# A change to a kernel

A Trainium2 kernel in raw Bass. Each change is traced through the code before it is run; then its result is given, and at the end why.

## The inputs

The reference program's inputs, by name, type and shape:

~~~text
x: float32 [128, 128, 256]
ctx_1024: float32 [128, 128, 256]
mask_1x1xSxS2_ik0: int32 [1, 1, 128, 128]
g_xattn: float32 [1]
g_ffn: float32 [1]
L0_xattn_Wv: float32 [256, 256]
L0_xattn_bv: float32 [256]
L0_xattn_Wk: float32 [256, 256]
L0_xattn_bk: float32 [256]
L0_xattn_Wq: float32 [256, 256]
L0_xattn_bq: float32 [256]
L0_xattn_Wo: float32 [256, 256]
L0_xattn_bo: float32 [256]
L0_ffn_weight: float32 [256, 256]
L0_ffn_aux_weight1: float32 [256, 256]
L0_ffn_aux_weight2: float32 [256, 256]
L0_ffn_bias: float32 [256]
~~~

## The kernel

This version passes the check below. Parts that the changes do not touch are left out, as marked.

~~~python
from contextlib import ExitStack
import concourse.bass as bass
from concourse import mybir
F32 = mybir.dt.float32
F32R = mybir.dt.float32r
I32 = mybir.dt.int32
ACT = mybir.ActivationFunctionType
ALU = mybir.AluOpType
AX = mybir.AxisListType
P = 128
E = 256
KT = E // P
H = 16
D = E // H
# ... lines 15 to 18 left out
PAIR = 2
TOK = PAIR * P
UNITS = PAIR * GROUPS
# ... lines 22 to 24 left out
def gated_xattn_block(nc, x, ctx, mask, g_xattn, g_ffn, Wv, bv, Wk, bk, Wq, bq, Wo, bo,
                      W1, W2, W3, b_ffn, out):
    N = x.shape[0]
    NP = N // PAIR
    BODY = 4
    x_v = x.rearrange("(p b) s e -> s p b e", b=PAIR)
    ctx_v = ctx.rearrange("(p b) s e -> s p b e", b=PAIR)
    out_v = out.rearrange("(p b) s e -> s p b e", b=PAIR)
    with ExitStack() as stack:
        def sb(name, shape, dt=F32):
            return stack.enter_context(nc.sbuf_tensor(name, shape, dt))
        def psum(name, shape):
            return stack.enter_context(nc.psum_tensor(name, shape, F32))
        def sem(name):
            return stack.enter_context(nc.semaphore(name))
        ident = sb("ident", [P, P])
        mask_i = sb("mask_i", [P, P], I32)
        far = sb("far", [P, P])
# ... lines 43 to 55 stand in the diff
        bo_g = sb("bo_g", [P, E])
# ... lines 57 to 63 stand in the diff
        gates = sb("gates", [P, 2])
        tgates = sb("tgates", [P, 2])
        x_in = [sb(f"x_in{i}", [P, PAIR, E]) for i in range(BODY)]
        ctx_in = [sb(f"ctx_in{i}", [P, PAIR, E]) for i in range(2)]
        xn = sb("xn", [P, PAIR, E])
        xT = sb("xT", [P, 2, KT, TOK], F32R)
        cT = sb("cT", [P, 2, KT, TOK], F32R)
        qT = sb("qT", [P, 2, KT, TOK], F32R)
        kT = sb("kT", [P, 2, KT, TOK], F32R)
# ... lines 73 to 86 stand in the diff
        den = [sb(f"den{i}", [P, G]) for i in range(4)]
        den_r = [sb(f"den_r{i}", [P, G]) for i in range(4)]
        att = [sb(f"att{i}", [P, G, P]) for i in range(2)]
        attT = [sb(f"attT{i}", [P, G, P]) for i in range(2)]
        aT = sb("aT", [P, 2, KT, TOK], F32R)
        ps_s = [psum(f"ps_s{i}", [P, G, P]) for i in range(2)]
        ps_attT = [psum(f"ps_attT{i}", [P, G, P]) for i in range(2)]
        ps_a = psum("ps_a", [P, KT, TOK])
        ps_m = [psum(f"ps_m{i}", [P, 512]) for i in range(3)]
        STEPS = ("v", "cT", "q", "o", "k", "yT", "f", "xT")
        BANK = {name: i % len(ps_m) for i, name in enumerate(STEPS)}
        first_landed = sem("first_landed")
        later_landed = sem("later_landed")
        consts_ready = sem("consts_ready")
        setup_pe = sem("setup_pe")
        setup_act = sem("setup_act")
        setup_dve = sem("setup_dve")
        x_landed = [sem(f"x_landed{i}") for i in range(BODY)]
# ... lines 105 to 125 stand in the diff
            def __init__(self, quot, rem):
                self.quot, self.rem = quot + rem // BODY if rem // BODY else quot, rem % BODY
                self.n = self.quot * BODY + self.rem if self.rem else self.quot * BODY
                self.known = isinstance(self.n, int)
            def times(self, per, plus):
                return self.quot * (BODY * per) + (self.rem * per + plus)
            def lap(self, ring, per):
                return self.quot * (BODY // ring * per) + (self.rem // ring + 1) * per
            def back(self, k):
                return Pair(self.quot, self.rem - k)
            def exists(self):
                return not self.known or 0 <= self.n < NP
        def turns(eng, body):
            for t in range(BODY):
                body(Pair(0, t))
# ... lines 141 to 147 stand in the diff
                eng.wait_ge(semaphore, value)
        def unit(b, u):
            return b.back(-(u // UNITS)), u % UNITS
        BY_ACT = (2, 3, 7)
        BY_DVE = tuple(u for u in range(UNITS) if u not in BY_ACT)
        def copied(b, u):
            for semaphore, units in ((attT_by_act, BY_ACT), (attT_by_dve, BY_DVE)):
# ... lines 155 to 157 left out
        def _(sp):
            def load_weight(dst, src, landed):
                sp.dma_start(dst[:], src.rearrange("(k p) n -> p k n", p=P)).then_inc(landed, 16)
            def load_first():
                for dst, src in ((wk_raw, Wk), (wv_raw, Wv), (wq_raw, Wq)):
                    load_weight(dst, src, first_landed)
                for i, src in enumerate((bq, bk)):
                    sp.dma_start(bqk_raw[:, i, :], src.rearrange("(a n) -> a n", a=1)).then_inc(first_landed, 16)
                sp.dma_start(bv_s[:], bv.rearrange("(k p) -> p k", p=P), allow_slow_non_contiguous=True).then_inc(first_landed, 16)
                for j, src in enumerate((g_xattn, g_ffn)):
                    sp.dma_start(gates[:, j:j + 1], src.rearrange("(a n) -> a n", a=1).to_broadcast([P, 1])).then_inc(first_landed, 16)
                sp.dma_start(mask_i[:], mask[0, 0]).then_inc(first_landed, 16)
            def load_later():
                for dst, src in ((w2_s, W2), (w3_s, W3), (w1_s, W1), (wo_raw, Wo)):
                    load_weight(dst, src, later_landed)
                for dst, src in ((bo_raw, bo), (bf_raw, b_ffn)):
                    sp.dma_start(dst[:], src.rearrange("(a n) -> a n", a=1)).then_inc(later_landed, 16)
            def early(value, most):
                return value if isinstance(value, int) else sp.snap(value, min_val=0, max_val=most)
            def load_x(p):
                n = early(p.n, NP - 1)
                wait(sp, y_ready, p.times(1, -3))
                sp.dma_start(x_in[p.rem][:], x_v[:, bass.ds(n, 1)].rearrange("s p b e -> s (p b) e")).then_inc(x_landed[p.rem], 16)
            def load_ctx(p):
                n = early(p.n, NP - 1)
                wait(sp, cT_done, p.times(1, -1))
                sp.dma_start(ctx_in[p.rem % 2][:], ctx_v[:, bass.ds(n, 1)].rearrange("s p b e -> s (p b) e")).then_inc(ctx_landed[p.rem % 2], 16)
            def spread(p):
                sp.wait_ge(k_ready, p.times(1, 1))
                for h in range(HT):
                    rows = slice(h * D, (h + 1) * D)
                    sp.dma_start(k_blocks[p.rem % 2][rows, :, h, :].bitcast(F32),
                                 kT[rows, :, :, :].rearrange("d a m n -> d (a m) n").bitcast(F32)).then_inc(blocks_landed[p.rem % 2], 16)
                for h in range(HT):
                    rows, other = slice(h * D, (h + 1) * D), (h + HT // 2) % HT * D
                    sp.dma_start(k_blocks[p.rem % 2][other:other + D, 0:KT, h, :].bitcast(F32),
                                 kT[rows, 0, :, :].bitcast(F32)).then_inc(blocks_landed[p.rem % 2], 16)
            def spread_q(p):
                sp.wait_ge(q_ready, p.times(1, 1))
                for odd in range(2):
                    own, other = slice(odd * HALF, (odd + 1) * HALF), slice((1 - odd) * HALF, (2 - odd) * HALF)
                    for part, rows in ((0, own), (1, other)):
                        sp.dma_start(q_parts[p.rem % 2][rows, odd, :, :].bitcast(F32),
                                     qT[own, part, :, :].bitcast(F32)).then_inc(q_landed[p.rem % 2], 16)
# ... lines 202 to 208 stand in the diff
                    load_x(t)
                    load_first()
# ... lines 211 to 216 stand in the diff
                    sp.wait_ge(setup_dve, BF_LOW)
                    sp.dma_start(bf_rows[1:2, :].bitcast(F32), bf_low[:].bitcast(F32)).then_inc(bias_landed, 16)
                if t.back(-2).exists():
                    load_ctx(t.back(-2))
                if t.exists():
                    spread_q(t)
                if t.back(-2).exists():
# ... lines 224 to 241 stand in the diff
                                    pattern=[[-1, P]], channel_multiplier=1).then_inc(consts_ready, 1)
            for i in range(2):
                nc.gpsimd.memset(v_gap[i][:].rearrange("p a b c d -> p (a b c d)"), 0.0).then_inc(consts_ready, 1)
            for i in range(2):
                nc.gpsimd.memset(k_blocks[i][:].rearrange("p a b c -> p (a b c)").bitcast(F32), 0.0).then_inc(consts_ready, 1)
            def rstd_steps(before, first, last):
                vp, r, a, b, nm = (ln_t[:, j, :] for j in range(5))
                moments = stat2[:].rearrange("p a b z -> p (a b) z")
                mean, var = moments[:, :, 0], moments[:, :, 1]
                steps = ((vp, var, c_eps[:], ALU.add), (r, vp, c_minus_half[:], ALU.pow),
                         (a, r, r, ALU.mult), (b, a, vp, ALU.mult), (a, b, c_minus_half[:], ALU.mult),
                         (b, a, c_three_halves[:], ALU.add), (r, r, b, ALU.mult),
                         (a, mean, r, ALU.mult), (nm, c_zero[:], a, ALU.subtract))
                assert len(steps) == RSTD
                for i in range(first, last):
                    nc.gpsimd.tensor_tensor(*steps[i]).then_inc(pool_step, 1)
                    pool.wait_ge(pool_step, before + i + 1)
            def normalise(which, dst, src, ready, i):
                j = which * PAIR + i
                nc.gpsimd.tensor_scalar(dst[:, i, :], src[:, i, :], ln_t[:, 1, j:j + 1], ln_t[:, 4, j:j + 1],
                                        ALU.mult, ALU.add).then_inc(ready, 1)
            RSTD = 9
            def weigh(b, u):
                pool.wait_ge(den_ready, b.times(UNITS, u + 1))
                wait(pool, attT_done, b.times(UNITS, u - 1))
# ... lines 267 to 273 stand in the diff
                    pool.wait_ge(stat1_ready, 1)
                    rstd_steps(0, 0, RSTD)
# ... lines 276 to 305 stand in the diff
            read_by = {"xT": (xT_ready, -1), "v": (v_ready, 0), "q": (q_ready, 0), "o": (y_ready, 2), "f": (th_ready, 3),
                       "cT": (cT_ready, -1), "yT": (yT_ready, 3), "k": (k_ready, -1)}
            def bank_of(name, t):
                k, turn, bank = STEPS.index(name), t, BANK[name]
                while True:
                    k -= 1
                    if k < 0:
                        k, turn = len(STEPS) - 1, turn.back(1)
                    if turn.known and turn.n < -1:
                        return ps_m[bank]
                    semaphore, lag = read_by[STEPS[k]]
                    if BANK[STEPS[k]] == bank and turn.back(lag).exists():
                        pe.wait_ge(semaphore, turn.back(lag).times(1, 1))
                        return ps_m[bank]
            def transposes(dst, src):
                for k in range(KT):
                    for b in range(PAIR):
# ... lines 323 to 340 stand in the diff
                                                start=(n == 0 and bias is None), stop=(n == len(terms) - 1))
                return last
            def setup(stage):
                turned, product = ps_attT[0][:].rearrange("p a b -> p (a b)"), ps_attT[1][:].rearrange("p a b -> p (a b)")
                def transpose_w(w):
                    for k in range(KT):
                        for j in range(KT):
                            last = nc.tensor.transpose(turned[:, j * E + k * P:j * E + (k + 1) * P], w[:, k, j * P:(j + 1) * P], ident[:])
                    last.then_inc(setup_pe, 1)
                def multiply(rhs):
                    for m in range(KT):
                        for k in range(KT):
                            last = nc.tensor.matmul(product[:, m * E:(m + 1) * E], wT_s[:, k, m * P:(m + 1) * P], rhs[:, k, :],
                                                    start=(k == 0), stop=(k == KT - 1))
                    last.then_inc(setup_pe, 1)
                if stage == 0:
                    pe.wait_ge(later_landed, LATER)
                    transpose_w(w2_s)
                if stage == 1:
                    pe.wait_ge(setup_dve, W2_T)
                    multiply(w3_s)
                if stage == 2:
                    pe.wait_ge(setup_dve, W23)
                    transpose_w(w1_s)
                if stage == 3:
                    pe.wait_ge(setup_dve, W1_T)
                    multiply(w23_s)
                if stage == 4:
                    o = ps_a[:, 0, :]
                    nc.tensor.matmul(o, ones_row[:], bo_raw[:], start=True, stop=False)
                    for k in range(KT):
                        last = nc.tensor.matmul(o, bv_wide[:, k, :], wo_raw[:, k, :], start=False, stop=(k == KT - 1))
                    last.then_inc(setup_pe, 1)
            def scores(b, u):
                n, m, odd = u // GROUPS, u % GROUPS // 2, u % 2
                if u == 0:
                    pe.wait_ge(q_landed[b.rem % 2], b.lap(2, 16 * 4))
                    pe.wait_ge(blocks_landed[b.rem % 2], b.lap(2, 16 * 2 * HT))
                wait(pe, negs_ready, b.times(UNITS, u - 1))
                for part in range(2):
                    last = nc.tensor.matmul(ps_s[u % 2][:], q_parts[b.rem % 2][:, odd, m, n * P:(n + 1) * P],
                                            k_blocks[b.rem % 2][:, part * KT + m, odd * G:(odd + 1) * G, n * P:(n + 1) * P],
                                            start=(part == 0), stop=(part == 1))
                last.then_inc(s_done, 1)
            def transpose_weights(b, u):
                pe.wait_ge(att_ready, b.times(UNITS, u + 1))
                before = unit(b, u - 2)
# ... lines 388 to 392 left out
            def weigh_values(b, u):
                n, m, odd = u // GROUPS, u % GROUPS // 2, u % 2
                if u == 0:
                    pe.wait_ge(v_ready, b.times(1, 1))
                    wait(pe, aT_ready, b.times(1, 0))
                pe.wait_ge(*copied(b, u))
                for j in range(G):
                    v = v_gap[b.rem % 2][:, n, m * G + j, odd:odd + 2, :].rearrange("p a d -> p (a d)")
                    last = nc.tensor.matmul(ps_a[j * SLOT:(j + 1) * SLOT, m, n * P:(n + 1) * P], v, attT[u % 2][:, j, :],
                                            start=(odd == 0), stop=(odd == 1), tile_position=(0, j * SLOT))
                last.then_inc(pv_done, 1)
            def body(t):
                nxt, b, c, d = t.back(-1), t.back(1), t.back(2), t.back(3)
                def ahead(u):
                    pair, unit_ahead = unit(b, u + 3)
                    if pair.exists():
                        scores(pair, unit_ahead)
                def attend(u):
                    pair, unit_before = unit(b, u - 1)
# ... lines 412 to 415 left out
                    if t.known and t.n == 0:
                        setup(u)
                def step(name, pair, ready, count, work, done):
                    if pair.exists():
                        dst = bank_of(name, t)
                        pe.wait_ge(ready, count)
                        work(dst).then_inc(done, 1)
                def pair_of(src):
                    return lambda dst: transposes(dst, [src[:, i, :] for i in range(PAIR)])
                if t.known and t.n == 0:
# ... lines 426 to 440 stand in the diff
                ahead(0)
                step("v", t, cT_ready, t.times(1, 1), lambda dst: project(dst, cT, wv_s), v_done)
# ... lines 443 to 458 stand in the diff
                attend(4)
                ahead(5)
                attend(5)
                ahead(6)
                step("f", d, yT_ready, d.times(1, 1), lambda dst: project(dst, yT, wf_s, bf_rows), f_done)
                attend(6)
                ahead(7)
                step("xT", nxt, xn_ready, nxt.times(PAIR, PAIR), pair_of(xn), xT_done)
                attend(7)
            turns(pe, body)
        @block.scalar
        def _(act):
            act.wait_ge(first_landed, FIRST)
# ... lines 472 to 487 stand in the diff
                for j in range(G):
                    last = nc.scalar.activation(probs[u % 4][:, j, :], negs[u % 2][:, j, :], ACT.Exp, scale=-1.0,
                                                bias=neg_max[u % 2][:, j:j + 1], accum_out=den[u % 4][:, j:j + 1])
                last.then_inc(probs_ready, 1)
            def copy_weights(b, u):
                act.wait_ge(attT_done, b.times(UNITS, u + 1))
                wait(act, pv_done, b.times(UNITS, u - 1))
                nc.scalar.activation(flat(attT[u % 2]), flat(ps_attT[u % 2]), ACT.Copy).then_inc(attT_by_act, 1)
            def high_of_ctx(p):
                high(cT, ps_m[BANK["cT"]], cT_done, p.times(1, 1), v_done, p.times(1, 0), cT_high)
# ... lines 498 to 515 stand in the diff
                    if u == 1 and c.exists():
                        high(aT, ps_a, pv_done, c.times(UNITS, UNITS), o_done, c.times(1, 0), aT_high)
                    if unit(b, u - 1)[0].exists() and (u - 1) % UNITS in BY_ACT:
                        copy_weights(*unit(b, u - 1))
                    if u == 2 and t.exists():
                        high_of_q(t)
                    if u == 7 and d.exists():
                        act.wait_ge(f_done, d.times(1, 1))
                        wait(act, res_ready, d.times(1, 0))
                        nc.scalar.activation(flat(th), ps_m[BANK["f"]][:], ACT.Tanh).then_inc(th_ready, 1)
                    if unit(b, u + 2)[0].exists():
                        expo(*unit(b, u + 2))
                    if u == 0 and t.exists():
                        act.wait_ge(v_done, t.times(1, 1))
                        wait(act, pv_done, t.times(UNITS, -UNITS))
                        nc.scalar.activation(v_gap[t.rem % 2][:, :, :, 0:3:2, :].rearrange("p b a z d -> p (b a) z d"),
                                             ps_m[BANK["v"]][:].rearrange("p (a z d) -> p a z d", z=2, d=D), ACT.Copy).then_inc(v_ready, 1)
                    if u == 1 and nxt.exists():
                        high_of_ctx(nxt)
                    if u == 4 and nxt.exists():
                        high_of_k(nxt)
                    if u == 4 and d.exists():
                        high(yT, ps_m[BANK["yT"]], yT_done, d.times(1, 1), f_done, d.times(1, 0), yT_high)
                    if u == 7 and nxt.exists():
                        high_of_x(nxt)
            turns(act, body)
        @block.vector
        def _(dve):
            def flat(a):
                return a.rearrange("p k n -> p (k n)")
            def setup_first():
                dve.wait_ge(first_landed, FIRST)
                def sort(dst, src, odd):
                    return (dst.rearrange("p k (m z f) -> p (k m) z f", m=KT, z=2)[:, :, odd, :].rearrange("p a (j d) -> p a j d", d=D),
                            src.rearrange("p k (m j z d) -> p (k m) j z d", m=KT, z=2, d=D)[:, :, :, odd, :])
                for odd in range(2):
                    nc.vector.tensor_copy(*sort(bqk_sorted[:, 1:2, :], bqk_raw[:, 1:2, :], odd))
                    last = nc.vector.tensor_scalar(*sort(bqk_sorted[:, 0:1, :], bqk_raw[:, 0:1, :], odd), -float(D) ** -0.5, None, ALU.mult)
                    nc.vector.tensor_copy(*sort(wk_sorted[:], wk_raw[:], odd))
# ... lines 555 to 565 stand in the diff
                last.then_inc(setup_dve, 1)
# ... lines 567 to 582 stand in the diff
                weights = ((wo_s, wo_g), (wf_s, w123_s))
                if stage == 0:
                    dve.wait_ge(setup_dve, OUT_BIAS)
                    nc.vector.tensor_copy(bf_rows[0:1, :], bf_raw[:])
                    for dst, src in weights:
                        last = nc.vector.tensor_copy(flat(dst[:, 0]), flat(src[:]))
                    last.then_inc(setup_dve, 1)
                if stage == 1:
                    dve.wait_ge(setup_dve, LATER_HIGH)
                    nc.vector.tensor_tensor(bf_low[:], bf_raw[:], bf_rows[0:1, :], ALU.subtract).then_inc(setup_dve, 1)
                    for dst, src in weights:
                        last = nc.vector.tensor_tensor(flat(dst[:, 1]), flat(src[:]), flat(dst[:, 0]), ALU.subtract)
                    last.then_inc(setup_dve, 1)
            def maxima(b, u):
                for j in range(G):
                    last = nc.vector.tensor_tensor_reduce(out=negs[u % 2][:, j, :], in0=ps_s[u % 2][:, j, :], in1=far[:], scale=1.0,
                                                          scalar=2 * FAR, op0=ALU.add, op1=ALU.min, accum_out=neg_max[u % 2][:, j:j + 1])
                last.then_inc(negs_ready, 1)
            def reciprocals(b, u):
                dve.wait_ge(probs_ready, b.times(UNITS, u + 1))
                nc.vector.reciprocal(den_r[u % 4][:], den[u % 4][:]).then_inc(den_ready, 1)
            def copy_weights(b, u):
# ... lines 605 to 625 stand in the diff
                for i in range(PAIR):
                    last = nc.vector.bn_stats(stat6[:, which, i, :], src[:, i, :])
                last.then_inc(dve_step, 1)
            def moments(which, ready):
                for i in range(PAIR):
                    last = nc.vector.bn_aggr(stat2[:, which, i, :], stat6[:, which, i, :])
                last.then_inc(ready, 1)
            def stats_of_x(p):
                dve.wait_ge(x_landed[p.rem], p.lap(BODY, 16))
                wait(dve, xn_ready, p.times(PAIR, 0))
# ... lines 636 to 659 stand in the diff
                    if summed[0].exists():
                        reciprocals(*summed)
                    if x_taken:
# ... lines 663 to 697 stand in the diff
                        setup_later(u - 3)
            turns(dve, body)
_INS = ["x", "ctx_1024", "mask_1x1xSxS2_ik0", "g_xattn", "g_ffn", "L0_xattn_Wv", "L0_xattn_bv", "L0_xattn_Wk",
        "L0_xattn_bk", "L0_xattn_Wq", "L0_xattn_bq", "L0_xattn_Wo", "L0_xattn_bo", "L0_ffn_weight",
        "L0_ffn_aux_weight1", "L0_ffn_aux_weight2", "L0_ffn_bias"]
# ... lines 703 to 717 left out
~~~

## The check

Each version is built for the chip and then run in the instruction-level simulator with its race detector on. The run must end, and the outputs must be finite and agree with the reference within bounds. A version can fail by a data race, a semaphore race, a deadlock, NaN or inf, wrong values, a read of memory that it has not written, or a refusal by the build. The simulator fills memory that was never written with NaN and refuses most reads of bytes that still belong to an earlier tile. The race detector takes semaphore waits and drains, with what follows from them, as order. Queue order serves between TensorE's matmuls and transposes, except in the row-tile case below; on another engine it does not order a compute instruction's write after an earlier compute instruction's read, whatever the distance. It also counts as data races, when nothing orders them, two engines on one PSUM bank and 32-partition quadrant, reads included; two matmuls from different row tiles of one tiling mode into one bank and quadrant; and two Pool instructions in which different Q7 cores both read or both write the same 16 partitions, the cores being counted from each operand's start partition. A wait on an engine's compute instruction covers its earlier compute instructions. Most reads of SBUF or PSUM bytes last written under another tensor's name are refused, padding included.

## Change 1, to the kernel above

~~~diff
--- before.py
+++ after.py
@@ -43,13 +43,10 @@
         wq_raw, wk_raw, wv_raw = (sb(n, [P, KT, E]) for n in ("wq_raw", "wk_raw", "wv_raw"))
         wq_s, wk_s, wv_s, wo_s, wf_s = (sb(n, [P, 2, KT, E], F32R) for n in ("wq_s", "wk_s", "wv_s", "wo_s", "wf_s"))
         wo_raw, w1_s, w2_s, w3_s = (sb(n, [P, KT, E]) for n in ("wo_raw", "w1_s", "w2_s", "w3_s"))
-        wo_g = sb("wo_g", [P, KT, E])
         wq_neg, wk_sorted = sb("wq_neg", [P, KT, E]), sb("wk_sorted", [P, KT, E])
         bqk_raw, bqk_sorted = sb("bqk_raw", [1, 2, E]), sb("bqk_sorted", [1, 2, E])
-        bqk = sb("bqk", [P, 2, KT])
-        wT_s = sb("wT_s", [P, KT, E])
-        w23_s = sb("w23_s", [P, KT, E])
-        w123_s = sb("w123_s", [P, KT, E])
+        bqk_low = sb("bqk_low", [1, 2, E], F32R)
+        bqk_rows = sb("bqk_rows", [P, 2, E], F32R)
         bv_s = sb("bv_s", [P, KT])
         bo_raw = sb("bo_raw", [1, E])
         bv_wide = sb("bv_wide", [P, KT, P])
@@ -57,7 +54,7 @@
         bf_raw = sb("bf_raw", [1, E])
         bf_low = sb("bf_low", [1, E], F32R)
         bf_rows = sb("bf_rows", [P, E], F32R)
-        ones_sq = sb("ones_sq", [P, P], F32R)
+        ones_wide = sb("ones_wide", [P, TOK], F32R)
         c_zero, c_eps, c_minus_half, c_three_halves = (sb(n, [P, 2 * PAIR]) for n in (
             "c_zero", "c_eps", "c_minus_half", "c_three_halves"))
         ones_row = sb("ones_row", [1, P])
@@ -73,14 +70,15 @@
         q_parts = [sb(f"q_parts{i}", [P, 2, KT, TOK], F32R) for i in range(2)]
         k_blocks = [sb(f"k_blocks{i}", [P, 2 * KT, HT, TOK], F32R) for i in range(2)]
         v_gap = [sb(f"v_gap{i}", [P, PAIR, H // 2, 3, D]) for i in range(2)]
-        y = [sb(f"y{i}", [P, PAIR, E]) for i in range(2)]
+        y = [sb(f"y{i}", [P, PAIR, E]) for i in range(4)]
         yn = sb("yn", [P, PAIR, E])
         yT = sb("yT", [P, 2, KT, TOK], F32R)
         th = sb("th", [P, PAIR, E])
-        res = [sb(f"res{i}", [P, PAIR, E]) for i in range(2)]
+        th_gated = sb("th_gated", [P, PAIR, E])
         stat6 = sb("stat6", [P, 2, PAIR, 6])
         stat2 = sb("stat2", [P, 2, PAIR, 2])
         ln_t = sb("ln_t", [P, 5, 2 * PAIR])
+        wo_g, wT_s, w23_s, w123_s = th_gated, y[1], y[2], y[3]
         negs = [sb(f"negs{i}", [P, G, P]) for i in range(2)]
         neg_max = [sb(f"neg_max{i}", [P, G]) for i in range(2)]
         probs = [sb(f"probs{i}", [P, G, P]) for i in range(4)]
@@ -105,21 +103,21 @@
         ctx_landed = [sem(f"ctx_landed{i}") for i in range(2)]
         q_landed = [sem(f"q_landed{i}") for i in range(2)]
         blocks_landed = [sem(f"blocks_landed{i}") for i in range(2)]
-        out_stored = [sem(f"out_stored{i}") for i in range(2)]
+        out_stored = [sem(f"out_stored{i}") for i in range(4)]
         (stat1_ready, xn_ready, xT_done, xT_high, xT_ready, cT_done, cT_high, cT_ready, k_done,
          k_high, k_ready, q_done, q_high, q_ready, v_done, v_ready, s_done, negs_ready, probs_ready,
          den_ready, att_ready, attT_done, attT_by_act, attT_by_dve, pv_done, aT_high, aT_ready,
          o_done, y_ready, stat2_ready, yn_ready, yT_done, yT_high, yT_ready, f_done, th_ready,
-         res_ready, dve_step, pool_step, scores_seen, x_biased, bias_landed) = (sem(n) for n in (
+         res_ready, dve_step, pool_step, scores_seen, x_biased, gated, bias_landed) = (sem(n) for n in (
              "stat1_ready", "xn_ready", "xT_done", "xT_high", "xT_ready", "cT_done", "cT_high",
              "cT_ready", "k_done", "k_high", "k_ready", "q_done", "q_high", "q_ready", "v_done",
              "v_ready", "s_done", "negs_ready", "probs_ready", "den_ready", "att_ready",
              "attT_done", "attT_by_act", "attT_by_dve", "pv_done", "aT_high", "aT_ready", "o_done",
              "y_ready", "stat2_ready", "yn_ready", "yT_done", "yT_high", "yT_ready", "f_done",
-             "th_ready", "res_ready", "dve_step", "pool_step", "scores_seen", "x_biased", "bias_landed"))
+             "th_ready", "res_ready", "dve_step", "pool_step", "scores_seen", "x_biased", "gated", "bias_landed"))
         CONSTS = 7
         FIRST, LATER = 16 * 9, 16 * 6
-        (SORTED, SETUP_HIGH, SETUP_LOW, SETUP_Q, BIAS_QK, W2_T, W23, W1_T, W123, OUT_BIAS, LATER_HIGH, BF_LOW,
+        (SORTED, SETUP_HIGH, BQK_LOW, SETUP_LOW, SETUP_Q, W2_T, W23, W1_T, W123, OUT_BIAS, LATER_HIGH, BF_LOW,
          LATER_LOW) = range(1, 14)
         block = stack.enter_context(nc.Block())
         class Pair:
@@ -141,7 +139,7 @@
             with eng.Fori(1, NP // BODY - 1) as i:
                 for r in range(BODY):
                     body(Pair(i, r))
-            for t in range(NP - BODY, NP + 3):
+            for t in range(NP - BODY, NP + 4):
                 body(Pair(t // BODY, t % BODY))
         def wait(eng, semaphore, value):
             if not isinstance(value, int) or value > 0:
@@ -202,7 +200,7 @@
             def store(p):
                 n, written = early(p.n, NP - 1), early(p.times(1, 1), NP)
                 sp.wait_ge(res_ready, written)
-                sp.dma_start(out_v[:, bass.ds(n, 1)].rearrange("s p b e -> s (p b) e"), res[p.rem % 2][:]).then_inc(out_stored[p.rem % 2], 16)
+                sp.dma_start(out_v[:, bass.ds(n, 1)].rearrange("s p b e -> s (p b) e"), y[p.rem][:]).then_inc(out_stored[p.rem], 16)
             def body(t):
                 if t.known and t.n == 0:
                     load_ctx(t)
@@ -211,6 +209,8 @@
                     load_ctx(t.back(-1))
                     load_x(t.back(-1))
                     load_later()
+                    sp.wait_ge(setup_dve, BQK_LOW)
+                    sp.dma_start(bqk_rows[1:2, :, :].bitcast(F32), bqk_low[:].bitcast(F32)).then_inc(bias_landed, 16)
                     sp.wait_ge(consts_ready, CONSTS)
                     spread(t)
                 if t.known and t.n == 1:
@@ -224,18 +224,19 @@
                     load_x(t.back(-2))
                 if t.back(-1).exists():
                     spread(t.back(-1))
-                if t.back(3).exists():
-                    store(t.back(3))
+                if t.back(4).exists():
+                    store(t.back(4))
             turns(sp, body)
             for o in out_stored:
-                sp.wait_ge(o, 16 * (NP // 2))
+                sp.wait_ge(o, 16 * (NP // 4))
         @block.gpsimd
         def _(pool):
             nc.gpsimd.memset(ident[:], 0.0).then_inc(consts_ready, 1)
             for tile, value in ((c_zero, 0.0), (c_eps, EPS), (c_minus_half, -0.5), (c_three_halves, 1.5)):
                 nc.gpsimd.memset(tile[:], value)
             nc.gpsimd.memset(ones_row[:], 1.0)
-            nc.gpsimd.memset(ones_sq[:].bitcast(F32), 1.0)
+            nc.gpsimd.memset(ones_wide[:].bitcast(F32), 1.0)
+            nc.gpsimd.memset(bqk_rows[:].rearrange("p a b -> p (a b)").bitcast(F32), 0.0)
             nc.gpsimd.memset(bf_rows[:].bitcast(F32), 0.0).then_inc(consts_ready, 1)
             pool.wait_ge(consts_ready, 2)
             nc.gpsimd.affine_select(out=ident[:], in_=ident[:], compare_op=ALU.not_equal, fill=1.0, base=0,
@@ -267,7 +268,7 @@
                 nc.gpsimd.tensor_tensor(att[u % 2][:], probs[u % 4][:], den_r[u % 4][:].unsqueeze(2).to_broadcast([P, G, P]),
                                         ALU.mult).then_inc(att_ready, 1)
             def body(t):
-                nxt, b, c = t.back(-1), t.back(1), t.back(2)
+                nxt, b, d, e = t.back(-1), t.back(1), t.back(3), t.back(4)
                 before = t.times(RSTD, RSTD)
                 if t.known and t.n == 0:
                     pool.wait_ge(x_landed[0], 16)
@@ -276,30 +277,38 @@
                     for i in range(PAIR):
                         normalise(0, xn, x_in[0], xn_ready, i)
                 for u in range(UNITS):
-                    if u == 4 and (nxt.exists() or c.exists()):
+                    if unit(b, u + 1)[0].exists():
+                        weigh(*unit(b, u + 1))
+                    if u == 0 and (nxt.exists() or d.exists()):
                         if nxt.exists():
                             wait(pool, xT_done, nxt.times(1, 0))
                             pool.wait_ge(x_landed[nxt.rem], nxt.lap(BODY, 16))
                             pool.wait_ge(stat1_ready, nxt.times(1, 1))
-                        if c.exists():
-                            wait(pool, yT_done, c.times(1, 0))
-                            pool.wait_ge(y_ready, c.times(1, 1))
-                            pool.wait_ge(stat2_ready, c.times(1, 1))
+                        if d.exists():
+                            wait(pool, yT_done, d.times(1, 0))
+                            pool.wait_ge(y_ready, d.times(1, 1))
+                            pool.wait_ge(stat2_ready, d.times(1, 1))
                         rstd_steps(before, 0, 5)
-                    if u == 5 and (nxt.exists() or c.exists()):
+                    if u == 1 and (nxt.exists() or d.exists()):
                         rstd_steps(before, 5, RSTD)
-                    if u == 1 and b.exists():
+                    for i in range(PAIR):
+                        if u == 2 and d.exists():
+                            normalise(1, yn, y[d.rem], yn_ready, i)
+                        if u == 3 and nxt.exists():
+                            normalise(0, xn, x_in[nxt.rem], xn_ready, i)
+                    if u == 4 and e.exists():
+                        pool.wait_ge(th_ready, e.times(1, 1))
+                        nc.gpsimd.tensor_tensor(th_gated[:].rearrange("p b e -> p (b e)"), th[:].rearrange("p b e -> p (b e)"),
+                                                tgates[:, 1:2].to_broadcast([P, PAIR * E]), ALU.mult).then_inc(gated, 1)
+                    if u == 5 and b.exists():
                         if b.known and b.n == 0:
                             pool.wait_ge(setup_dve, OUT_BIAS)
                         nc.gpsimd.tensor_tensor(x_in[b.rem][:], x_in[b.rem][:], bo_g[:].unsqueeze(1).to_broadcast([P, PAIR, E]),
                                                 ALU.add).then_inc(x_biased, 1)
-                    for i in range(PAIR):
-                        if u == 7 and c.exists():
-                            normalise(1, yn, y[c.rem % 2], yn_ready, i)
-                        if u == 6 and nxt.exists():
-                            normalise(0, xn, x_in[nxt.rem], xn_ready, i)
-                    if unit(b, u + 1)[0].exists():
-                        weigh(*unit(b, u + 1))
+                    if u == 6 and e.exists():
+                        pool.wait_ge(gated, e.times(1, 1))
+                        nc.gpsimd.tensor_tensor(y[e.rem][:].rearrange("p b e -> p (b e)"), th_gated[:].rearrange("p b e -> p (b e)"),
+                                                y[e.rem][:].rearrange("p b e -> p (b e)"), ALU.add).then_inc(res_ready, 1)
             turns(pool, body)
         @block.tensor
         def _(pe):
@@ -323,18 +332,19 @@
                         last = nc.tensor.transpose(dst[:, k * TOK + b * P:k * TOK + (b + 1) * P], src[b][:, k * P:(k + 1) * P], ident[:])
                 return last
             PARTS = ((0, 0), (0, 1), (1, 0))
-            def project_T(dst, w, src):
+            def project_T(dst, w, src, bias):
                 for m in range(KT):
+                    nc.tensor.matmul(dst[:, m * TOK:(m + 1) * TOK], bias[:, m * P:(m + 1) * P], ones_wide[:], start=True, stop=False)
                     terms = [(k, a, b) for k in range(KT) for a, b in PARTS]
                     for n, (k, a, b) in enumerate(terms):
                         last = nc.tensor.matmul(dst[:, m * TOK:(m + 1) * TOK], w[:, a, k, m * P:(m + 1) * P], src[:, b, k, :],
-                                                start=(n == 0), stop=(n == len(terms) - 1))
+                                                start=False, stop=(n == len(terms) - 1))
                 return last
             def project(dst, src, w, bias=None):
                 for i in range(PAIR):
                     o = dst[:, i * E:(i + 1) * E]
                     if bias is not None:
-                        nc.tensor.matmul(o, ones_sq[:], bias[:], start=True, stop=False)
+                        nc.tensor.matmul(o, ones_wide[:, 0:P], bias[:], start=True, stop=False)
                     terms = [(k, a, b) for k in range(KT) for a, b in PARTS]
                     for n, (k, a, b) in enumerate(terms):
                         last = nc.tensor.matmul(o, src[:, a, k, i * P:(i + 1) * P], w[:, b, k, :],
@@ -426,15 +436,10 @@
                     pe.wait_ge(consts_ready, 3)
                     pe.wait_ge(ctx_landed[0], 16)
                     pair_of(ctx_in[0])(ps_m[BANK["cT"]]).then_inc(cT_done, 1)
-                    pe.wait_ge(setup_dve, SORTED)
-                    for i in range(2):
-                        for m in range(KT):
-                            last = nc.tensor.matmul(ps_a[:, 0, i * KT + m:i * KT + m + 1], bqk_sorted[:, i, m * P:(m + 1) * P],
-                                                    ones_row[:, 0:1], start=True, stop=True)
-                    last.then_inc(setup_pe, 1)
+                    pe.wait_ge(bias_landed, 16)
                     pe.wait_ge(cT_ready, 1)
                     pe.wait_ge(setup_dve, SETUP_Q)
-                    project_T(ps_m[BANK["k"]], wk_s, cT).then_inc(k_done, 1)
+                    project_T(ps_m[BANK["k"]], wk_s, cT, bqk_rows[:, 1, :]).then_inc(k_done, 1)
                     pe.wait_ge(k_ready, 1)
                     pe.wait_ge(xn_ready, PAIR)
                     pair_of(xn)(ps_m[BANK["xT"]]).then_inc(xT_done, 1)
@@ -443,16 +448,16 @@
                 attend(0)
                 ahead(1)
                 step("cT", nxt, ctx_landed[nxt.rem % 2], nxt.lap(2, 16), pair_of(ctx_in[nxt.rem % 2]), cT_done)
-                step("q", t, xT_ready, t.times(1, 1), lambda dst: project_T(dst, wq_s, xT), q_done)
+                step("q", t, xT_ready, t.times(1, 1), lambda dst: project_T(dst, wq_s, xT, bqk_rows[:, 0, :]), q_done)
                 attend(1)
                 ahead(2)
                 if t.known and t.n == 2:
                     pe.wait_ge(setup_dve, LATER_LOW)
-                    pe.wait_ge(bias_landed, 16)
+                    pe.wait_ge(bias_landed, 32)
                 step("o", c, aT_ready, c.times(1, 1), lambda dst: project(dst, aT, wo_s), o_done)
                 attend(2)
                 ahead(3)
-                step("k", nxt, cT_ready, nxt.times(1, 1), lambda dst: project_T(dst, wk_s, cT), k_done)
+                step("k", nxt, cT_ready, nxt.times(1, 1), lambda dst: project_T(dst, wk_s, cT, bqk_rows[:, 1, :]), k_done)
                 attend(3)
                 ahead(4)
                 step("yT", d, yn_ready, d.times(PAIR, PAIR), pair_of(yn), yT_done)
@@ -472,16 +477,11 @@
             nc.scalar.activation(tgates[:], gates[:], ACT.Tanh).then_inc(setup_act, 1)
             def flat(a):
                 return a[:].rearrange("p a b -> p (a b)")
-            def high(dst, src, done, count, free, freed, ready, bias=None):
+            def high(dst, src, done, count, free, freed, ready):
                 act.wait_ge(done, count)
                 wait(act, free, freed)
                 src = src[:] if len(src.shape) == 2 else flat(src)
-                if bias is None:
-                    last = nc.scalar.activation(dst[:, 0].rearrange("p k n -> p (k n)"), src, ACT.Copy)
-                else:
-                    for m in range(KT):
-                        last = nc.scalar.activation(dst[:, 0, m, :], src[:, m * TOK:(m + 1) * TOK], ACT.Identity, bias=bias[:, m:m + 1])
-                last.then_inc(ready, 1)
+                nc.scalar.activation(dst[:, 0].rearrange("p k n -> p (k n)"), src, ACT.Copy).then_inc(ready, 1)
             def expo(b, u):
                 act.wait_ge(negs_ready, b.times(UNITS, u + 1))
                 wait(act, att_ready, b.times(UNITS, u - 3))
@@ -498,18 +498,17 @@
             def high_of_k(p):
                 if not p.known or p.n > 0:
                     act.wait_ge(blocks_landed[(p.rem - 1) % 2], p.back(1).lap(2, 16 * 2 * HT))
-                high(kT, ps_m[BANK["k"]], k_done, p.times(1, 1), cT_ready, p.times(1, 0), k_high, bqk[:, 1, :])
+                high(kT, ps_m[BANK["k"]], k_done, p.times(1, 1), cT_ready, p.times(1, 0), k_high)
             def high_of_q(p):
                 if not p.known or p.n > 0:
                     act.wait_ge(q_landed[(p.rem - 1) % 2], p.back(1).lap(2, 16 * 4))
-                high(qT, ps_m[BANK["q"]], q_done, p.times(1, 1), xT_ready, p.times(1, 0), q_high, bqk[:, 0, :])
+                high(qT, ps_m[BANK["q"]], q_done, p.times(1, 1), xT_ready, p.times(1, 0), q_high)
             def high_of_x(p):
                 high(xT, ps_m[BANK["xT"]], xT_done, p.times(1, 1), q_done, p.times(1, 0), xT_high)
             def body(t):
                 nxt, b, c, d = t.back(-1), t.back(1), t.back(2), t.back(3)
                 if t.known and t.n == 0:
                     high_of_ctx(t)
-                    act.wait_ge(setup_dve, BIAS_QK)
                     high_of_k(t)
                     high_of_x(t)
                 for u in range(UNITS):
@@ -555,11 +554,14 @@
                     last = nc.vector.tensor_scalar(*sort(wq_neg[:], wq_raw[:], odd), -float(D) ** -0.5, None, ALU.mult)
                 last.then_inc(setup_dve, 1)
                 dve.wait_ge(setup_dve, SORTED)
+                dve.wait_ge(consts_ready, 2)
+                nc.vector.tensor_copy(bqk_rows[0:1, :, :], bqk_sorted[:])
                 nc.vector.tensor_copy(bv_wide[:], bv_s[:].unsqueeze(2).to_broadcast([P, KT, P]))
                 for dst, src in ((wk_s, wk_sorted), (wv_s, wv_raw)):
                     last = nc.vector.tensor_copy(flat(dst[:, 0]), flat(src[:]))
                 last.then_inc(setup_dve, 1)
                 dve.wait_ge(setup_dve, SETUP_HIGH)
+                nc.vector.tensor_tensor(bqk_low[:], bqk_sorted[:], bqk_rows[0:1, :, :], ALU.subtract).then_inc(setup_dve, 1)
                 nc.vector.tensor_copy(flat(wq_s[:, 0]), flat(wq_neg[:]))
                 for dst, src in ((wk_s, wk_sorted), (wv_s, wv_raw)):
                     last = nc.vector.tensor_tensor(flat(dst[:, 1]), flat(src[:]), flat(dst[:, 0]), ALU.subtract)
@@ -567,16 +569,14 @@
                 dve.wait_ge(setup_dve, SETUP_LOW)
                 nc.vector.tensor_scalar(far[:], mask_i[:], 0, FAR, ALU.is_equal, ALU.mult)
                 nc.vector.tensor_tensor(flat(wq_s[:, 1]), flat(wq_neg[:]), flat(wq_s[:, 0]), ALU.subtract).then_inc(setup_dve, 1)
-                dve.wait_ge(setup_pe, 1)
-                nc.vector.tensor_copy(flat(bqk[:]), ps_a[:, 0, 0:2 * KT]).then_inc(setup_dve, 1)
             def setup_products(stage):
                 if stage < 4:
                     dst, src = ((wT_s, ps_attT[0]), (w23_s, ps_attT[1]), (wT_s, ps_attT[0]), (w123_s, ps_attT[1]))[stage]
-                    dve.wait_ge(setup_pe, stage + 2)
+                    dve.wait_ge(setup_pe, stage + 1)
                     nc.vector.tensor_copy(flat(dst[:]), flat(src[:])).then_inc(setup_dve, 1)
                 if stage == 4:
                     dve.wait_ge(setup_act, 1)
-                    dve.wait_ge(setup_pe, 6)
+                    dve.wait_ge(setup_pe, 5)
                     nc.vector.tensor_scalar(flat(wo_g[:]), flat(wo_raw[:]), tgates[:, 0:1], None, ALU.mult)
                     nc.vector.tensor_scalar(bo_g[:], ps_a[:, 0, :], tgates[:, 0:1], None, ALU.mult).then_inc(setup_dve, 1)
             def setup_later(stage):
@@ -605,21 +605,15 @@
                 dve.wait_ge(attT_done, b.times(UNITS, u + 1))
                 wait(dve, pv_done, b.times(UNITS, u - 1))
                 nc.vector.tensor_copy(flat(attT[u % 2][:]), flat(ps_attT[u % 2][:])).then_inc(attT_by_dve, 1)
-            def low(dst, src, high_ready, count, ready, bias=None):
+            def low(dst, src, high_ready, count, ready):
                 dve.wait_ge(high_ready, count)
                 src = src[:] if len(src.shape) == 2 else flat(src[:])
-                if bias is None:
-                    last = nc.vector.tensor_tensor(flat(dst[:, 1]), src, flat(dst[:, 0]), ALU.subtract)
-                else:
-                    for m in range(KT):
-                        last = nc.vector.scalar_tensor_tensor(dst[:, 1, m, :], src[:, m * TOK:(m + 1) * TOK], bias[:, m:m + 1],
-                                                              dst[:, 0, m, :], ALU.add, ALU.subtract)
-                last.then_inc(ready, 1)
+                nc.vector.tensor_tensor(flat(dst[:, 1]), src, flat(dst[:, 0]), ALU.subtract).then_inc(ready, 1)
             def low_of_ctx(p):
                 low(cT, ps_m[BANK["cT"]], cT_high, p.times(1, 1), cT_ready)
             def low_of_k(p):
                 wait(dve, s_done, p.times(UNITS, -UNITS))
-                low(kT, ps_m[BANK["k"]], k_high, p.times(1, 1), k_ready, bqk[:, 1, :])
+                low(kT, ps_m[BANK["k"]], k_high, p.times(1, 1), k_ready)
             def low_of_x(p):
                 low(xT, ps_m[BANK["xT"]], xT_high, p.times(1, 1), xT_ready)
             def stats(which, src):
@@ -636,24 +630,26 @@
                 stats(0, x_in[p.rem])
             def body(t):
                 nxt, b, c, d = t.back(-1), t.back(1), t.back(2), t.back(3)
-                taken = min(t.n + (t.n > 0), NP) + max(0, t.n - 2) if t.known else t.times(2, -1)
+                first, x_pair = t.known and t.n == 0, t.back(-2)
+                taken = min(t.n + 2, NP) + max(0, t.n - 2) if t.known else t.times(2, 0)
                 if t.known and t.n == 0:
                     nc.vector.memset(stat2[:].rearrange("p a b c -> p (a b c)"), 1.0)
                     stats_of_x(t)
-                    taken = 1
-                    dve.wait_ge(dve_step, taken)
+                    dve.wait_ge(dve_step, 1)
                     moments(0, stat1_ready)
                     setup_first()
                     low_of_ctx(t)
                     low_of_k(t)
                     low_of_x(t)
                 for u in range(UNITS):
-                    x_taken, y_taken = u == 1 and nxt.exists(), u == 4 and c.exists()
+                    x_taken, y_taken = u == 7 and x_pair.exists(), u == 4 and c.exists()
                     coming, summed, behind = unit(b, u + 2), unit(b, u + 1), unit(b, u - 1)
                     if coming[0].exists():
                         dve.wait_ge(s_done, coming[0].times(UNITS, coming[1] + 1))
                         dve.sem_inc(scores_seen, 1)
                         maxima(*coming)
+                    if behind[0].exists() and behind[1] in BY_DVE:
+                        copy_weights(*behind)
                     if x_taken or y_taken:
                         taken = taken + 1
                         dve.wait_ge(dve_step, taken)
@@ -663,35 +659,33 @@
                         moments(0, stat1_ready)
                     if y_taken:
                         moments(1, stat2_ready)
-                    if behind[0].exists() and behind[1] in BY_DVE:
-                        copy_weights(*behind)
                     if u == 1 and c.exists():
                         low(aT, ps_a, aT_high, c.times(1, 1), aT_ready)
                     if u == 0 and t.exists() and not (t.known and t.n == 0):
                         low_of_x(t)
-                    if u == 0 and nxt.exists():
+                    if u == 0 and first:
                         stats_of_x(nxt)
+                        dve.wait_ge(dve_step, 2)
+                        moments(0, stat1_ready)
+                    if u == 6 and x_pair.exists():
+                        stats_of_x(x_pair)
                     if u == 2 and t.exists():
-                        low(qT, ps_m[BANK["q"]], q_high, t.times(1, 1), q_ready, bqk[:, 0, :])
+                        low(qT, ps_m[BANK["q"]], q_high, t.times(1, 1), q_ready)
                     if u == 2 and nxt.exists():
                         low_of_ctx(nxt)
                     if u == 3 and c.exists():
                         dve.wait_ge(x_biased, c.times(1, 1))
+                        wait(dve, out_stored[c.rem], c.lap(4, 16) - 16)
                         dve.wait_ge(o_done, c.times(1, 1))
-                        nc.vector.tensor_tensor(flat(y[c.rem % 2][:]), ps_m[BANK["o"]][:], flat(x_in[c.rem][:]),
+                        nc.vector.tensor_tensor(flat(y[c.rem][:]), ps_m[BANK["o"]][:], flat(x_in[c.rem][:]),
                                                 ALU.add).then_inc(y_ready, 1)
                         wait(dve, yn_ready, c.times(PAIR, 0))
                         dve.wait_ge(y_ready, c.times(1, 1))
-                        stats(1, y[c.rem % 2])
+                        stats(1, y[c.rem])
                     if u == 5 and nxt.exists():
                         low_of_k(nxt)
                     if u == 5 and d.exists():
                         low(yT, ps_m[BANK["yT"]], yT_high, d.times(1, 1), yT_ready)
-                    if u == 7 and d.exists():
-                        dve.wait_ge(th_ready, d.times(1, 1))
-                        wait(dve, out_stored[d.rem % 2], d.lap(2, 16) - 16)
-                        nc.vector.scalar_tensor_tensor(flat(res[d.rem % 2][:]), flat(th[:]), tgates[:, 1:2], flat(y[d.rem % 2][:]),
-                                                       ALU.mult, ALU.add).then_inc(res_ready, 1)
                     if t.known and t.n == 0:
                         setup_products(u)
                     if t.known and t.n == 1 and u in (3, 4):
~~~

### Trace

1. Hunks in order.
 - Buffers: `wo_g, wT_s, w23_s, w123_s` become aliases of `th_gated, y[1], y[2], y[3]`. `bqk` goes and `bqk_low`, `bqk_rows` come. `ones_sq` becomes `ones_wide`. `y` has four slots and `res` goes.
 - Semaphores: `out_stored` has four entries, `gated` is new, and BQK_LOW replaces BIAS_QK. Turns run to NP+3.
 - SP: `store` reads `y[p.rem]` one turn later, and a DMA writes `bqk_rows[1:2]`.
 - Pool: `rstd_steps` moves to u=0 and u=1 and pairs nxt with d. `weigh` comes first, and the residual add moves here.
 - PE: q and k take their bias from a matmul, and the `setup_pe` column step goes.
 - ACT: `high` loses its bias.
 - DVE: `low` loses its bias, x statistics run at u=6 and u=7 for t+2, and the residual instruction goes.

2. Aliases. Shapes match: [P,2,256] against [P,KT=2,256]. They are Python names of one tensor, so no foreign-name read arises. `w123_s` is last read by `setup_later` at t=1, before `LATER_LOW`. PE waits for `LATER_LOW` at t=2 before its first "o", and every `y` write waits for `o_done`. `th_gated` is first written after `th_ready`, which lies behind the same PE wait. Both uses are ordered.

3. `setup_dve` counts: sorted 1, high 2, `bqk_low` 3, low 4, q 5, W2_T 6, and so on to LATER_LOW 13. The 13 names match `range(1, 14)`. `setup_pe` now gets 5 increments, with waits stage+1 and 5, which is consistent.

4. Is the bias row written before its read? Pool memsets `bqk_rows` before the `bf_rows` memset that brings `consts_ready` to 2. DVE waits for 2 before copying row 0. SP waits BQK_LOW before filling row 1, and PE waits `bias_landed` 16. The second `bias_landed` DMA is issued at t=1, after SP has waited for `k_ready` and `q_ready`, which come from PE work after that wait of 16. No mixed increments. `project_T` starts each half with the bias matmul (128 rows, 256 columns). The second half's start clears bits only after the first group has ended, so the sums hold.

5. x statistics. `taken` at t=0 is min(2,NP)=2, for pairs 0 and 1, and u=7 waits for 3. At t=2 it is 4, y makes 5 and x makes 6. At t=4 `times(2,0)` gives 8, and min(6)+2 is also 8. `stats_of_x(t+2)` needs `x_landed`. SP's `load_x(t+2)` waits `y_ready` t-1, which DVE gives at u=3 of this turn at the latest. It also waits `xn_ready` 2(t+2), which Pool gives at u=3. No cycle.

6. Residual. ACT writes `th` for d after `res_ready` >= d. Pool makes that res in the same turn at u=6, with inputs from the turn before. `th_gated` is rewritten only after `th_ready`, which lies behind the previous `res_ready`. The `y` slot write waits `out_stored` 16*quot, and that store is issued two turns earlier. The final wait is 16*(NP//4) per slot, which matches.

7. `ln_t` and `x_in`. The rstd writes come after `xT_done` and `yT_done` of the previous normalise reads. The bias write of `x_in[b]` follows `xT_done` of pair b, or that pair's attention chain at the tail. Ordered.

8. `stat2`. `moments = stat2[:].rearrange("p a b z -> p (a b) z")` covers both halves in every `rstd_steps`, whether or not d exists. Step 0 reads var, and step index 7, `(a, mean, r, ALU.mult)`, reads the mean of all four columns. DVE writes half 1 in `moments(1, stat2_ready)` at u=4 for c. For c>=1 the preceding `wait(dve, yn_ready, c.times(PAIR, 0))` asks for pair c-1=d normalised, which Pool does at u=2 of the same turn, after step 7. That covers t>=3.

9. At t=2, c is pair 0, so the value is 0 and `wait` emits nothing. Pool at t=2 still runs the steps, since nxt=3 exists: indices 0 to 4 at u=0 and 5 to 8 at u=1. Index 7 reads `stat2[:,1]` mean. Is DVE's write at t=2, u=4 behind it by another route?

10. Routes from Pool to DVE at t=2, b=1. Pool's order is weigh unit 1, steps 0-4, weigh unit 2, steps 5-8, weigh unit 3. Only an event from step 5-8 or later would cover index 7.
 - DVE waits `x_biased` 1, which Pool gave at t=1.
 - Maxima at u=4 waits `s_done` of unit 6, from `ahead(3)`. PE is by then past attend(2), whose `transpose_weights` would wait for att unit 2. attend(3) comes later.
 - `reciprocals` of unit 5 waits `probs_ready` from ACT u=3. `expo` of unit 5 waits `att_ready` 8+2, and ACT's `copy_weights` of unit 2 reaches att unit 2.
 - `copy_weights` on DVE at u=4 would concern unit 3, which is BY_ACT, so there is no wait.
 - The o, q, k and cT steps wait on DVE, ACT and DMA. Pair 3's `xn_ready` is waited by PE's xT after ahead(7), and by DVE itself only at u=6.
 - `pool_step` is waited only by Pool.
 The furthest Pool event covered is weigh unit 2, issued before steps 5-8. The body of attend is partly left out, but its unit argument at that point is 2.

11. The opposite direction: Pool before index 7 waits `stat1_ready` 4, given at DVE t=1 u=7, and `den_ready` of unit 2, given at DVE t=2 u=1. Neither lies after the u=4 write. So the Pool read and the DVE write of `stat2[:,1]` have no order. Before the change the steps at that turn waited `stat2_ready` of c. The t=1 read lies before t=2's `weigh` events.

12. Does the value matter? The half-1 result at t=2 is never used by a normalise, as d does not exist, so outputs would stay right. The bytes still overlap between two engines, and the detector judges order by waits.

13. Weighing: waits elsewhere close and no hang appears. The first fault in time is the `stat2` pair at t=2: Pool's mean read at u=1 against DVE's `bn_aggr` write at u=4, with the guard vanishing at c=0. A data race is the forecast. The remaining doubt is an unseen wait in attend.

Verdict before the run: it fails with a data race (chance of passing: 14 in 100).

### Result

The version failed with a data race.

~~~text
RaceCondition: Single-core race (core 0)
WRITE(stat2) without proper synchronization with prior op READ(stat2) which is Pool instruction #72, but this WRITE is only synchronized with Pool instructions through #69.
Prior Instruction I-618 :  PL TensorTensor wait:S[pool_step]>=34 out=[dt.float32@ln_t_set+8:[[20, 128], [1, 4]]] in=[dt.float32@stat2_set:[[8, 128], [2, 4]], dt.float32@ln_t_set+4:[[20, 128], [1, 4]]] op=AluOpType.mult  update:S[pool_step]++1
Current Instruction I-5574 : DVE BNStatsAggregate out=[dt.float32@stat2_set+4:[[8, 128], [1, 2]]] in=[dt.float32@stat6_set+12:[[24, 128], [1, 6]]] 
~~~

## Trying a fix

Steps 9 and 10 found it. Pool #72 is index 7 of turn 2's `rstd_steps` (27 + 7 gives `pool_step` 34); #69 is the weighing of unit 2. DVE must learn that those steps are over, which `pool_step` 36 tells, as `yn_ready` does from turn 3.

~~~diff
--- before.py
+++ after.py
@@ -659,4 +659,6 @@
                         moments(0, stat1_ready)
                     if y_taken:
+                        if c.known and c.n == 0:
+                            dve.wait_ge(pool_step, 36)
                         moments(1, stat2_ready)
                     if u == 1 and c.exists():
~~~

Nine setup steps and nine in each of turns 0, 1 and 2 make 36, so the `bn_aggr` write follows Pool's read. Pool's steps 5 to 8 need nothing from DVE after u=1, hence no deadlock. Each later increment follows Pool's own wait on the counted ones, so no semaphore race. Half 0 is guarded by `xn_ready`. What remains is a fault that this early stop hid, in the moved residual or at the tail. Chance of passing: 87 in 100.

The patched version passed the check.

The run confirms that the wait orders the `bn_aggr` write after Pool's read and that the check finds no further fault; the patched version was not run on a chip. It cures the fault. The count 36 also takes in index 8, which does not touch `stat2`; 35 would do. DVE at t=2, u=4 now waits for Pool's steps. The printed code shows no second place to mend.

## Why change 1 failed

The rule, from the check: a write after another engine's read needs an order from waits or drains that covers the read, directly or through other engines, even where the value read is never used. Before the change the Pool steps at t=2 waited `stat2_ready` of `c`, so they read the half of pair 0 after DVE had written it.

By the code only the checker objects: the racing columns of `ln_t` serve `normalise(1, ...)`, first run at t=3 after they are recomputed. Not run on a chip.

The trace in hindsight. The forecast was right. Steps 8 to 11 decided the case and hold: both halves are read in every `rstd_steps`, no guard exists at c=0, Pool is covered only through `weigh` of unit 2, and there is no reverse order.

Step 5's counts 3, 5, 6 and 8 also hold on a recount, as does step 11's `stat1_ready` 4.

Step 10 leaned on the partly left-out `attend`. The result settles that doubt, since the message stops at #69. Step 12's view that outputs stay right is supported by the code, but not run. The trace named no second fault, and the patched version passed without one.

To carry over. When a combined computation reads the state of two pipelined streams and one stream is moved a turn later, check each trip where the delayed stream's slot is read without being needed. A guard whose count is 0 there emits no wait, so the next write to that slot needs another order that covers the read, be it a direct wait or a chain of waits through other engines.
